# A change to a kernel

A Trainium2 kernel in Tile for eight cores. Each change is traced through the code before it is run; then its result is given, and at the end why.

## The inputs

From the reference program:

~~~python
kernel_name = 'mk_adaln_d1_jaxref_r8_71baa8'
_drawn_inputs = setup_float32
def setup_float32(seed: int=0):
    np.random.seed(seed)
    _w = jnp.asarray
    def _L0_attn_setup():
        import jax, jax.numpy as jnp
        import numpy as np
        HIDDEN = 256
        KEY = 256
        EPS = 1e-05
        key = jax.random.key(0)
        k1, k2, k3 = jax.random.split(key, 3)
        B, S = (4, 256)
        x = jax.random.normal(k1, (B, S, HIDDEN), dtype=jnp.float32)
        bq = 1.0 / np.sqrt(HIDDEN)
        qkv = jax.random.uniform(k2, (HIDDEN, KEY * 3), minval=-bq, maxval=bq, dtype=jnp.float32)
        bo = 1.0 / np.sqrt(KEY)
        o_proj = jax.random.uniform(k3, (KEY, HIDDEN), minval=-bo, maxval=bo, dtype=jnp.float32)
        gamma = jnp.ones((HIDDEN,), dtype=jnp.float32)
        beta = jnp.zeros((HIDDEN,), dtype=jnp.float32)
        return {'x': x, 'qkv': qkv, 'o_proj': o_proj, 'gamma': gamma, 'beta': beta}
    _L0_attn_in = _L0_attn_setup()
    def _L0_ffn_setup():
        import jax, jax.numpy as jnp
        import numpy as np
        TOP_K = 4
        key = jax.random.key(0)
        ks = jax.random.split(key, 8)
        B, S, D, E, H, HS = (2, 256, 256, 16, 128, 512)
        scaled = lambda k, shape, fan: jax.random.normal(k, shape, jnp.float32) * fan ** (-0.5)
        return {'x': jax.random.normal(ks[0], (B, S, D), jnp.float32), 'w_router': scaled(ks[1], (D, E), D), 'we1': scaled(ks[2], (E, D, H), D), 'we3': scaled(ks[3], (E, D, H), D), 'we2': scaled(ks[4], (E, H, D), H), 'ws1': scaled(ks[5], (D, HS), D), 'ws3': scaled(ks[6], (D, HS), D), 'ws2': scaled(ks[7], (HS, D), HS)}
    _L0_ffn_in = _L0_ffn_setup()
    _L0_c = _w((lambda *s: np.random.randn(*s).astype(np.float32) * 0.05)(2, 256))
    _L0_wmod = _w((lambda *s: np.random.randn(*s).astype(np.float32) * 0.05)(256, 6 * 256) * 256 ** (-0.5))
    _d = {'L0_attn_x': _L0_attn_in['x'], 'L0_attn_qkv': _L0_attn_in['qkv'], 'L0_attn_o_proj': _L0_attn_in['o_proj'], 'L0_attn_gamma': _L0_attn_in['gamma'], 'L0_attn_beta': _L0_attn_in['beta'], 'L0_ffn_w_router': _L0_ffn_in['w_router'], 'L0_ffn_we1': _L0_ffn_in['we1'], 'L0_ffn_we3': _L0_ffn_in['we3'], 'L0_ffn_we2': _L0_ffn_in['we2'], 'L0_ffn_ws1': _L0_ffn_in['ws1'], 'L0_ffn_ws3': _L0_ffn_in['ws3'], 'L0_ffn_ws2': _L0_ffn_in['ws2'], 'L0_c': _L0_c, 'L0_wmod': _L0_wmod}
    _x0 = _d['L0_attn_x']
    _d['L0_attn_x'] = jax.random.normal(jax.random.fold_in(jax.random.key(0), 1), (2, 1024, 256), dtype=_x0.dtype)
    del _x0
    return _d
def setup_float32(seed=0):
    import zlib
    import numpy as np
    out = dict(_drawn_inputs(seed))
    spreads = {'L0_attn_gamma': (1.0, 0.6), 'L0_attn_beta': (0.0, 0.8)}
    factors = {'L0_attn_qkv': 5.127,
     'L0_attn_o_proj': 5.288,
     'L0_ffn_w_router': 3.585,
     'L0_ffn_we1': 3.366,
     'L0_ffn_we3': 3.273,
     'L0_ffn_we2': 3.227,
     'L0_ffn_ws1': 7.321,
     'L0_ffn_ws3': 6.899,
     'L0_ffn_ws2': 6.845}
    for name, (base, spread) in spreads.items():
        noise = np.random.default_rng([zlib.crc32(name.encode()), seed]).standard_normal(out[name].shape)
        drawn = base * np.exp(spread * noise) if base else spread * noise
        out[name] = jnp.asarray(drawn.astype(out[name].dtype))
    for name, factor in factors.items():
        out[name] = (out[name] * factor).astype(out[name].dtype)
    return out
def setup_inputs():
    return {k: jnp.asarray(v).astype(jnp.bfloat16) for k, v in setup_float32(0).items()}
~~~

## The kernel

This version passes the check below. Lines that stand in the diff are not repeated here, as marked.

~~~python
# ... lines 1 to 14 stand in the diff
def input_shard_spec():
    return {"L0_attn_x": ("core_a", None, None), "L0_c": ("core_a", None)}
def mask_table():
    t = np.zeros((4, 128, 512), np.float32)
    p = np.arange(128)
    for j in range(4):
        for m in range(4):
            ok = (j ^ m) <= j
            bad = (p[None, :] > p[:, None]) | ((p[None, :] == p[:, None]) & (not ok))
            t[j, :, 128 * m : 128 * m + 128] = np.where(bad, NEG, 0.0)
    return t.astype(ml_dtypes.bfloat16)
# ... lines 26 to 33 stand in the diff
def kernel(tc, ins, outs):
    nc = tc.nc
    out = outs[0]
    x = ins["L0_attn_x"]
# ... lines 38 to 53 stand in the diff
        tc.psum_pool(name="ps", bufs=1) as pp,
    ):
        s.preload_act_table_set("natural_log_exp_and_others")
        T = lambda shape, dt, name: sb.tile(shape, dt, name=name)
        PB = lambda name: pp.tile([128, 512], F32, name=name, tag="b", bufs=6)
        PH = lambda name, dt=F16: pp.tile([128, 1024], dt, name=name, tag="b", bufs=6)
        cT = T([128, 2], BF, "cT")
        s.dma_start(out=cT[:], in_=ins["L0_c"][0].rearrange("(k c) -> k c", c=2))
# ... lines 62 to 68 stand in the diff
        wmod = T([128, 2, 1536], BF, "wmod")
        wmv = ins["L0_wmod"].rearrange("(k c) n -> k c n", c=2)
        s.dma_start(out=wmod[:, :, 0:512], in_=wmv[:, :, 0:512])
        ident = T([128, 128], BF, "ident")
        s.dma_start(out=ident[:], in_=ident_d[:, :])
        qkv = T([128, 2, 768], BF, "qkv")
        sy.dma_start(out=qkv[:], in_=ins["L0_attn_qkv"].rearrange("(c k) n -> k c n", c=2))
        gb_ = T([128, 2, 2], BF, "gb_")
        sy.dma_start(out=gb_[:, 0], in_=ins["L0_attn_gamma"].rearrange("(c k) -> k c", c=2))
        sy.dma_start(out=gb_[:, 1], in_=ins["L0_attn_beta"].rearrange("(c k) -> k c", c=2))
        wo = T([128, 2, 256], BF, "wo")
        sy.dma_start(out=wo[:], in_=ins["L0_attn_o_proj"].rearrange("(c k) n -> k c n", c=2))
        sy.dma_start(out=wmod[:, :, 512:1536], in_=wmv[:, :, 512:1536])
        wr = T([128, 2, 16], BF, "wr")
        ws1 = T([128, 2, 512], BF, "ws1")
        ws3 = T([128, 2, 512], BF, "ws3")
        ws2 = T([128, 4, 256], BF, "ws2")
        w1 = T([128, 16, 2, 128], BF, "w1")
# ... lines 87 to 182 stand in the diff
            for w in range(3):
                tp = PH("wtp", BF)
                tv = tp[:, 0:512].rearrange("p (b d) -> p b d", b=2)
                for b in range(2):
                    for c in range(2):
                        t.transpose(
                            tv[:, b, 128 * c : 128 * c + 128],
                            qkv[:, c, 256 * w + 128 * b : 256 * w + 128 * b + 128], ident[:],
                        )
                s.activation(wT[:, w], tv, AF.Copy)
            mm = T([128, 2, 256], F16, "mm")
            mp = PB("mp")
            mpv = mp[:].rearrange("p (c e) -> p c e", c=2)
            for c in range(2):
                for b in range(2):
                    t.matmul(mpv[:, c], lhsT=wT[:, 0, b, 128 * c : 128 * c + 128], rhs=wT[:, 1, b], start=b == 0, stop=b == 1)
            for c in range(2):
                s.activation(mm[:, c], mpv[:, c], AF.Copy, scale=gbf[:, 0, c : c + 1])
            bps = PB("bps")
            for i, off in enumerate((0, 512)):
                for b in range(2):
                    for c in range(2):
                        t.matmul(
                            bps[:, 2 * i + b : 2 * i + b + 1],
                            lhsT=qkv[:, c, off + 128 * b : off + 128 * b + 128], rhs=gb_[:, 1, c : c + 1],
# ... lines 208 to 214 stand in the diff
                    t.matmul(
# ... lines 216 to 241 stand in the diff
                    t.matmul(psg[:, 256 * i : 256 * i + 256], lhsT=scB[:, c], rhs=wmod[:, c, off : off + 256], start=c == 0, stop=c == 1)
            gg = T([128, 2, 256], F32, "gg")
            gs = T([128, 512], F32, "gs")
            gab = T([128, 512], F32, "gab")
            s.activation(gab[:], psg[:], AF.Abs, scale=2.0)
# ... lines 247 to 296 stand in the diff
                for c in range(2):
                    t.matmul(
                        sp[:].rearrange("p (m i) -> p m i", m=4), lhsT=qT[:, c, 128 * qt : 128 * qt + 128],
                        rhs=zT[:, :, kh, c], start=c == 0, stop=c == 1 and not masked,
# ... lines 301 to 317 stand in the diff
                    i = 0
                    for idx, kh in parts:
                        for m in range(4):
# ... lines 321 to 360 stand in the diff
            m8 = T([128, 2, 8], F32, "m8")
            nm = T([128, 2], F32, "nm")
            lr = T([128, 2, 20], F32, "lr")
            ex = T([128, 2, 2, 16], F32, "ex")
# ... lines 365 to 371 stand in the diff
                    t.matmul(rp[:, 0:16], lhsT=h2[:, k, c], rhs=wr[:, c], start=c == 0, stop=c == 1)
                v.tensor_copy(lg[:, k, 0:16], rp[:, 0:16])
                v.max(m8[:, k], lg[:, k, 0:16])
# ... lines 375 to 428 stand in the diff
                        dst = phys_of(arm, 0)
# ... lines 430 to 443 stand in the diff
~~~

## The check

Each version is built for the chip and then run in the instruction-level simulator with its race detector on. The run must end, and the outputs must be finite and agree with the reference within bounds. A version can fail by a data race, a semaphore race, a deadlock, NaN or inf, wrong values, a read of memory that it has not written, or a refusal by the build. The simulator fills memory that was never written with NaN and refuses most reads of bytes that still belong to an earlier tile. Tile gives a tile its slot at its first write; tiles of one tag take their slots in the order in which the code first writes them, while other ready work may be reordered; a deadlock over slots is found when the kernel is built. The race detector takes semaphore waits and drains, with what follows from them, as order. Queue order serves between TensorE's matmuls and transposes, except in the row-tile case below; on another engine it does not order a compute instruction's write after an earlier compute instruction's read, whatever the distance. It also counts as data races, when nothing orders them, two engines on one PSUM bank and 32-partition quadrant, reads included; two matmuls from different row tiles of one tiling mode into one bank and quadrant; and two Pool instructions in which different Q7 cores both read or both write the same 16 partitions, the cores being counted from each operand's start partition. A wait on an engine's compute instruction covers its earlier compute instructions. Most reads of SBUF or PSUM bytes last written under another tensor's name are refused, padding included.

## Change 1, to the kernel above

~~~diff
--- before.py
+++ after.py
@@ -1,14 +1,15 @@
 import ml_dtypes
 import numpy as np
+import concourse.bass as bass
 from concourse import mybir
 from concourse.libnrt import PhysicalAddress, get_dma_mask_from_physical, logical_to_physical_core_id
 BF = mybir.dt.bfloat16
 F16 = mybir.dt.float16
 F32 = mybir.dt.float32
-I32 = mybir.dt.int32
 AF = mybir.ActivationFunctionType
 ALU = mybir.AluOpType
 AX = mybir.AxisListType
+ENG = mybir.EngineType
 NEG = -1e30
 EPS = 1e-5
 NARM = 512
@@ -26,8 +27,10 @@
 def phys_of(arm, rank):
     lg = arm.logical - arm.logical % 8 + rank
     return logical_to_physical_core_id(lg, arm.node_id_4, trn_type="TRN2")
-def engines(src, dst, n):
-    free = get_dma_mask_from_physical(src, dst)
+def engines(src, dsts, n):
+    free = 0xFFFF
+    for d in dsts:
+        free &= get_dma_mask_from_physical(src, d)
     mine = [e for e in range(16) if free >> e & 1][:n]
     assert len(mine) == n
     return sum(1 << e for e in mine)
@@ -38,16 +41,13 @@
     v, s, t, g, sy = nc.vector, nc.scalar, nc.tensor, nc.gpsimd, nc.sync
     ident_d = nc.inline_tensor(np.eye(128).astype(ml_dtypes.bfloat16), name="ident_tab")
     mask_d = nc.inline_tensor(mask_table(), name="mask_tab")
-    def after(inst, dep, why):
-        tc.add_manual_dep(
-            inst.ins, dep.ins.name,
-            mybir.DependencyInfo(mybir.DependencyClass.Sync, mybir.DependencyReason.DATA), reason=why,
-        )
-    def behind(inst, dep, why):
-        tc.add_manual_dep(
-            inst.ins, dep.ins.name,
-            mybir.DependencyInfo(mybir.DependencyClass.NoSync, mybir.DependencyReason.DATA), reason=why,
-        )
+    cw_d = [nc.dram_tensor(f"cw_dram{k}", [16, 128], BF) for k in range(2)]
+    def dep(inst, on, cls, why):
+        tc.add_manual_dep(inst.ins, on.ins.name, mybir.DependencyInfo(cls, mybir.DependencyReason.DATA), reason=why)
+    def after(inst, on, why):
+        dep(inst, on, mybir.DependencyClass.Sync, why)
+    def behind(inst, on, why):
+        dep(inst, on, mybir.DependencyClass.NoSync, why)
     with (
         tc.sbuf_pool(name="sb", bufs=1) as sb,
         tc.sbuf_pool(name="wk", bufs=3) as wk,
@@ -62,7 +62,7 @@
         xq = T([128, 2, 256], BF, "xq")
         xv = x[0].rearrange("(k p j) d -> j p k d", p=128, j=4)
         masks = T([128, 512], BF, "masks")
-        for arm in tc.SwitchCoreId([mybir.EngineType.SP], n=128):
+        for arm in tc.SwitchCoreId([ENG.SP], n=128):
             j = arm.logical % 4
             sy.dma_start(out=xq[:], in_=xv[j])
             sy.dma_start(out=masks[:], in_=mask_d[j])
@@ -87,96 +87,73 @@
         w3 = T([128, 16, 2, 128], BF, "w3")
         w2 = T([128, 16, 256], BF, "w2")
         sy.dma_start(out=wr[:], in_=ins["L0_ffn_w_router"].rearrange("(k c) n -> k c n", c=2))
-        sy.dma_start(out=ws1[:], in_=ins["L0_ffn_ws1"].rearrange("(k c) n -> k c n", c=2))
-        sy.dma_start(out=ws3[:], in_=ins["L0_ffn_ws3"].rearrange("(k c) n -> k c n", c=2))
-        sy.dma_start(out=ws2[:], in_=ins["L0_ffn_ws2"].rearrange("(n p) d -> p n d", p=128))
         fin = T([128, 8, 2, 256], BF, "fin")
         g.memset(fin[:], 0.0)
         zT = T([128, 4, 2, 2, 128], F16, "zT")
         zn = T([128, 4, 2, 256], F16, "zn")
         eps = T([128, 1], F32, "eps")
+        one = T([128, 1], F32, "one")
+        lg = T([128, 2, 20], F32, "lg")
         v.memset(eps[:], EPS)
-        one = T([128, 1], F32, "one")
         v.memset(one[:], 1.0)
-        e1 = T([128, 2], F32, "e1")
-        s.activation(e1[:], cT[:], AF.Exp, scale=-1.0)
-        v.tensor_scalar(e1[:], e1[:], 1.0, None, op0=ALU.add)
-        v.reciprocal(e1[:], e1[:])
-        scT = T([128, 2], BF, "scT")
-        v.tensor_tensor(scT[:], e1[:], cT[:], op=ALU.mult)
-        scB = T([128, 2, 128], BF, "scB")
-        v.tensor_copy(scB[:], scT[:].unsqueeze(2).to_broadcast([128, 2, 128]))
-        ps0 = PB("ps0")
-        for c in range(2):
-            t.matmul(ps0[:], lhsT=scB[:, c], rhs=wmod[:, c, 0:512], start=c == 0, stop=c == 1)
-        c1 = T([128, 256], F16, "c1")
-        sa = T([128, 256], F16, "sa")
-        s.activation(c1[:], ps0[:, 256:512], AF.Identity, bias=one[:])
-        s.activation(sa[:], ps0[:, 0:256], AF.Copy)
-        st = T([128, 2, 6], F32, "st")
-        mv = T([128, 2, 2], F32, "mv")
-        rs = T([128, 2], F32, "rs")
-        xm = T([128, 2, 256], F16, "xm")
-        h = T([128, 2, 256], F16, "h")
-        st2 = T([128, 2, 6], F32, "st2")
-        mv2 = T([128, 2, 2], F32, "mv2")
-        rs2 = T([128, 2], F32, "rs2")
-        nb2 = T([128, 2], F32, "nb2")
-        id16 = T([128, 128], F16, "id16")
-        g.tensor_copy(id16[:], ident[:])
-        def rstd(dst, var):
-            s.activation(dst, var, AF.Ln, bias=eps[:])
-            return s.activation(dst, dst, AF.Exp, scale=-0.5)
-        for k in range(2):
-            v.bn_stats(st[:, k], xq[:, k])
-            v.bn_aggr(mv[:, k], st[:, k])
-        for k in range(2):
-            rstd(rs[:, k : k + 1], mv[:, k, 1:2])
-        for k in range(2):
-            v.scalar_tensor_tensor(xm[:, k], xq[:, k], mv[:, k, 0:1], c1[:], op0=ALU.subtract, op1=ALU.mult)
-        for k in range(2):
-            v.scalar_tensor_tensor(h[:, k], xm[:, k], rs[:, k : k + 1], sa[:], op0=ALU.mult, op1=ALU.add)
-            v.bn_stats(st2[:, k], h[:, k])
-            v.bn_aggr(mv2[:, k], st2[:, k])
-        for k in range(2):
-            rstd(rs2[:, k : k + 1], mv2[:, k, 1:2])
+        v.memset(lg[:], NEG)
         with tc.collective(
-            replica_groups=[list(range(8))], shared_outs=[zT[:, 1:4], zn[:, 1:4], fin[:, 1:8]], sems=4
+            replica_groups=[list(range(8))], shared_outs=[zT[:, 1:4], zn[:, 1:4], fin[:, 1:8]], sems=6
         ) as cc:
-            zsem, fsem = cc.sems[0:2], cc.sems[2:4]
-            evacs = []
+            zsem, fsem = cc.sems[0:4], cc.sems[4:6]
+            e1 = T([128, 2], F32, "e1")
+            scT = T([128, 2], BF, "scT")
+            scB = T([128, 2, 128], BF, "scB")
+            s.activation(e1[:], cT[:], AF.Exp, scale=-1.0)
+            v.tensor_scalar(e1[:], e1[:], 1.0, None, op0=ALU.add)
+            v.reciprocal(e1[:], e1[:])
+            v.tensor_tensor(scT[:], e1[:], cT[:], op=ALU.mult)
+            v.tensor_copy(scB[:], scT[:].unsqueeze(2).to_broadcast([128, 2, 128]))
+            ps0 = PB("ps0")
+            for c in range(2):
+                t.matmul(ps0[:], lhsT=scB[:, c], rhs=wmod[:, c, 0:512], start=c == 0, stop=c == 1)
+            c1 = T([128, 256], F16, "c1")
+            sa = T([128, 256], F16, "sa")
+            s.activation(c1[:], ps0[:, 256:512], AF.Identity, bias=one[:])
+            s.activation(sa[:], ps0[:, 0:256], AF.Copy)
+            st = T([128, 2, 6], F32, "st")
+            mv = T([128, 2, 2], F32, "mv")
+            rs = T([128, 2], F32, "rs")
+            xm = T([128, 2, 256], F16, "xm")
+            h = T([128, 2, 256], F16, "h")
+            st2 = T([128, 2, 6], F32, "st2")
+            mv2 = T([128, 2, 2], F32, "mv2")
+            rs2 = T([128, 2], F32, "rs2")
+            id16 = T([128, 128], F16, "id16")
+            g.tensor_copy(id16[:], ident[:])
+            def rstd(dst, var):
+                s.activation(dst, var, AF.Ln, bias=eps[:])
+                return s.activation(dst, dst, AF.Exp, scale=-0.5)
+            for k in range(2):
+                v.bn_stats(st[:, k], xq[:, k])
+                v.bn_aggr(mv[:, k], st[:, k])
+                rstd(rs[:, k : k + 1], mv[:, k, 1:2])
+            v.scalar_tensor_tensor(xm[:, 0], xq[:, 0], mv[:, 0, 0:1], c1[:], op0=ALU.subtract, op1=ALU.mult)
+            v.scalar_tensor_tensor(h[:, 0], xm[:, 0], rs[:, 0:1], sa[:], op0=ALU.mult, op1=ALU.add)
+            v.bn_stats(st2[:, 0], h[:, 0])
+            v.bn_aggr(mv2[:, 0], st2[:, 0])
+            rstd(rs2[:, 0:1], mv2[:, 0, 1:2])
+            v.scalar_tensor_tensor(xm[:, 1], xq[:, 1], mv[:, 1, 0:1], c1[:], op0=ALU.subtract, op1=ALU.mult)
             v.tensor_scalar(zn[:, 0, 0], h[:, 0], mv2[:, 0, 0:1], rs2[:, 0:1], op0=ALU.subtract, op1=ALU.mult)
-            v.scalar_tensor_tensor(nb2[:, 0:1], mv2[:, 1, 0:1], -1.0, rs2[:, 1:2], op0=ALU.mult, op1=ALU.mult)
-            s.activation(zn[:, 0, 1], h[:, 1], AF.Identity, bias=nb2[:, 0:1], scale=rs2[:, 1:2])
-            for k in range(2):
+            v.scalar_tensor_tensor(h[:, 1], xm[:, 1], rs[:, 1:2], sa[:], op0=ALU.mult, op1=ALU.add)
+            v.bn_stats(st2[:, 1], h[:, 1])
+            v.bn_aggr(mv2[:, 1], st2[:, 1])
+            rstd(rs2[:, 1:2], mv2[:, 1, 1:2])
+            v.tensor_scalar(zn[:, 0, 1], h[:, 1], mv2[:, 1, 0:1], rs2[:, 1:2], op0=ALU.subtract, op1=ALU.mult)
+            def z_transpose(k):
                 ztp = PH("ztp")
                 for c in range(2):
                     t.transpose(ztp[:, 128 * c : 128 * c + 128], zn[:, 0, k, 128 * c : 128 * c + 128], id16[:])
-                evacs.append(v.tensor_copy(zT[:, 0, k], ztp[:, 0:256].rearrange("p (c i) -> p c i", c=2)))
-            for arm in tc.SwitchCoreId([mybir.EngineType.Pool], n=NARM):
-                r = arm.logical % 8
-                me = arm.pa.phys
-                for buf, sem in ((zT, zsem[0]), (zn, zsem[1])):
-                    for m in range(1, 4):
-                        dst = phys_of(arm, r ^ m)
-                        pa = PhysicalAddress.from_phys(dst)
-                        cc.remote_dma(
-                            buf[:, m], buf[:, 0], remote_sem=sem, pid=pa.pnc, routing_id=pa.rid,
-                            dma_engine_mask=engines(me, dst, 16),
-                        )
-            cc.wait_inc(zsem[0], 48, acquire=[zT[:, 1:4]])
-            cc.wait_inc(zsem[1], 48, acquire=[zn[:, 1:4]])
-            for q in range(2):
-                es = slice(8 * q, 8 * q + 8)
-                for w, nm in ((w1, "L0_ffn_we1"), (w3, "L0_ffn_we3")):
-                    d = sy.dma_start(out=w[:, es], in_=ins[nm][es].rearrange("e (k c) h -> k e c h", c=2))
-                    after(d, evacs[1], "weights behind the exchange")
-                d = sy.dma_start(out=w2[:, es], in_=ins["L0_ffn_we2"][es].rearrange("e h d -> h e d"))
-                after(d, evacs[1], "weights behind the exchange")
+                return v.tensor_copy(zT[:, 0, k], ztp[:, 0:256].rearrange("p (c i) -> p c i", c=2))
             gbf = T([128, 2, 2], F32, "gbf")
-            v.tensor_copy(gbf[:], gb_[:])
+            g.tensor_copy(gbf[:], gb_[:])
             gk = T([128, 2], F32, "gk")
-            v.tensor_scalar(gk[:], gbf[:, 0], 1.0 / 16.0, None, op0=ALU.mult)
+            g.tensor_scalar(gk[:], gbf[:, 0], 1.0 / 16.0, None, op0=ALU.mult)
             wo16 = T([128, 2, 256], F16, "wo16")
             g.tensor_copy(wo16[:], wo[:])
             wT = T([128, 3, 2, 256], F16, "wT")
@@ -208,7 +185,7 @@
                             start=c == 0, stop=c == 1,
                         )
             bqv = T([128, 4], F16, "bqv")
-            v.tensor_copy(bqv[:], bps[:, 0:4])
+            s.activation(bqv[:], bps[:, 0:4], AF.Copy)
             qbp = PB("qbp")
             for c in range(2):
                 for b in range(2):
@@ -216,26 +193,41 @@
                         qbp[:, c : c + 1], lhsT=wT[:, 1, b, 128 * c : 128 * c + 128], rhs=bqv[:, b : b + 1],
                         start=b == 0, stop=b == 1,
                     )
+            evacs = [z_transpose(k) for k in range(2)]
+            for arm in tc.SwitchCoreId([ENG.Pool], n=NARM):
+                r = arm.logical % 8
+                me = arm.pa.phys
+                to = [phys_of(arm, r ^ m) for m in range(1, 4)]
+                for i, (buf, k) in enumerate(((zT, 0), (zT, 1), (zn, 0), (zn, 1))):
+                    dsts = []
+                    for m in range(1, 4):
+                        pa = PhysicalAddress.from_phys(to[m - 1])
+                        dsts.append(bass.Dst(buf[:, m, k], rid=pa.rid, pnc=pa.pnc, write_sem=zsem[i].sem))
+                    cc.remote_dma_fused(
+                        [bass.RemoteDMATransfer(dma_engine_mask=engines(me, to, 16), srcs=[buf[:, 0, k]], dsts=dsts)]
+                    )
+            for i, (buf, k) in enumerate(((zT, 0), (zT, 1), (zn, 0), (zn, 1))):
+                cc.wait_inc(zsem[i], 48, acquire=[buf[:, 1:4, k]])
+            def weights(o, i):
+                after(sy.dma_start(out=o, in_=i), evacs[1], "weights behind the exchange")
+            weights(ws1[:], ins["L0_ffn_ws1"].rearrange("(k c) n -> k c n", c=2))
+            weights(ws3[:], ins["L0_ffn_ws3"].rearrange("(k c) n -> k c n", c=2))
+            for q in range(2):
+                es = slice(8 * q, 8 * q + 8)
+                for w, nm in ((w1, "L0_ffn_we1"), (w3, "L0_ffn_we3")):
+                    weights(w[:, es], ins[nm][es].rearrange("e (k c) h -> k e c h", c=2))
+            weights(ws2[:], ins["L0_ffn_ws2"].rearrange("(n p) d -> p n d", p=128))
+            weights(w2[:], ins["L0_ffn_we2"].rearrange("e h d -> h e d"))
             qb = T([128, 2], F32, "qb")
             v.tensor_tensor(qb[:], qbp[:, 0:2], gk[:], op=ALU.mult)
-            bvB = T([128, 2, 128], F16, "bvB")
-            v.tensor_copy(bvB[:], bqv[:, 2:4].unsqueeze(2).to_broadcast([128, 2, 128]))
-            bvp = PB("bvp")
-            for b in range(2):
-                t.matmul(bvp[:, 0:256], lhsT=bvB[:, b], rhs=wo16[:, b], start=b == 0, stop=b == 1)
-            bvo = T([128, 256], F32, "bvo")
-            s.activation(bvo[:], bvp[:, 0:256], AF.Copy)
             qT = T([128, 2, 256], F16, "qT")
             for k in range(2):
                 qp = PB("qp")
                 for c in range(2):
                     for d in range(2):
                         t.matmul(qp[:, 128 * c : 128 * c + 128], lhsT=mm[:, d, 128 * c : 128 * c + 128], rhs=zT[:, 0, k, d], start=d == 0, stop=d == 1)
-                for c in range(2):
-                    s.activation(
-                        qT[:, c, 128 * k : 128 * k + 128], qp[:, 128 * c : 128 * c + 128], AF.Identity,
-                        bias=qb[:, c : c + 1], scale=gk[:, c : c + 1],
-                    )
+                s.activation(qT[:, 0, 128 * k : 128 * k + 128], qp[:, 0:128], AF.Identity, bias=qb[:, 0:1], scale=gk[:, 0:1])
+                v.tensor_scalar(qT[:, 1, 128 * k : 128 * k + 128], qp[:, 128:256], gk[:, 1:2], qb[:, 1:2], op0=ALU.mult, op1=ALU.add)
             psg = PB("psg")
             for i, off in enumerate((512, 1280)):
                 for c in range(2):
@@ -247,50 +239,54 @@
             v.tensor_scalar(gs[:], psg[:], 0.0, 0.5, op0=ALU.is_ge, op1=ALU.subtract)
             v.scalar_tensor_tensor(gg[:].rearrange("p i n -> p (i n)"), gab[:], 0.5, gs[:], op0=ALU.max, op1=ALU.mult)
             ga, gbm = gg[:, 0], gg[:, 1]
+            vo = T([128, 2, 256], F16, "vo")
+            vp = PB("vp")
+            vpv = vp[:].rearrange("p (c e) -> p c e", c=2)
+            for c in range(2):
+                for b in range(2):
+                    t.matmul(vpv[:, c], lhsT=wT[:, 2, b, 128 * c : 128 * c + 128], rhs=wo16[:, b], start=b == 0, stop=b == 1)
+            for c in range(2):
+                v.scalar_tensor_tensor(vo[:, c], vpv[:, c], gbf[:, 0, c : c + 1], ga, op0=ALU.mult, op1=ALU.mult)
+            bvB = T([128, 2, 128], F16, "bvB")
+            g.tensor_copy(bvB[:], bqv[:, 2:4].unsqueeze(2).to_broadcast([128, 2, 128]))
+            bvp = PB("bvp")
+            for b in range(2):
+                t.matmul(bvp[:, 0:256], lhsT=bvB[:, b], rhs=wo16[:, b], start=b == 0, stop=b == 1)
+            bvo = T([128, 256], F32, "bvo")
+            s.activation(bvo[:], bvp[:, 0:256], AF.Copy)
             psb = PB("psb")
             for i, off in enumerate((768, 1024)):
-                for cc_ in range(2):
+                for c_ in range(2):
                     for c in range(2):
                         t.matmul(
-                            psb[:, 2 * i + cc_ : 2 * i + cc_ + 1],
-                            lhsT=wmod[:, c, off + cc_ : off + 256 : 2], rhs=scT[:, c : c + 1],
+                            psb[:, 2 * i + c_ : 2 * i + c_ + 1],
+                            lhsT=wmod[:, c, off + c_ : off + 256 : 2], rhs=scT[:, c : c + 1],
                             start=c == 0, stop=c == 1,
                         )
             sbc = T([128, 2, 2], F32, "sbc")
-            v.tensor_copy(sbc[:, 0], psb[:, 0:2])
-            v.tensor_scalar(sbc[:, 1], psb[:, 2:4], 1.0, None, op0=ALU.add)
-            vo = T([128, 2, 256], F16, "vo")
-            vp = PB("vp")
-            vpv = vp[:].rearrange("p (c e) -> p c e", c=2)
-            for c in range(2):
-                for b in range(2):
-                    t.matmul(vpv[:, c], lhsT=wT[:, 2, b, 128 * c : 128 * c + 128], rhs=wo16[:, b], start=b == 0, stop=b == 1)
-            for c in range(2):
-                v.scalar_tensor_tensor(vo[:, c], vpv[:, c], gbf[:, 0, c : c + 1], ga, op0=ALU.mult, op1=ALU.mult)
+            s.activation(sbc[:, 0], psb[:, 0:2], AF.Copy)
+            s.activation(sbc[:, 1], psb[:, 2:4], AF.Identity, bias=one[:])
             base = T([128, 2, 256], F32, "base")
             for k in range(2):
                 g.tensor_tensor(base[:, k], h[:, k], bvo[:], op=ALU.add)
                 g.tensor_tensor(base[:, k], base[:, k], ga, op=ALU.mult)
                 g.tensor_tensor(base[:, k], base[:, k], xq[:, k], op=ALU.add)
-            sel = T([128, 16, 128], BF, "sel")
-            g.tensor_copy(sel[:], ident[:, 0:16].unsqueeze(2).to_broadcast([128, 16, 128]))
-            cwb = T([128, 2, 128], BF, "cwb")
-            g.memset(cwb[:], 0.0)
-            lg = T([128, 2, 20], F32, "lg")
-            v.memset(lg[:], NEG)
-            mx = T([128, 3], F32, "mx")
-            nmx = T([128, 2], F32, "nmx")
+            rgb = T([128, 256], F32, "rgb")
+            v.reciprocal(rgb[:], gbm)
+            nmx = T([128, 4], F32, "nmx")
             sm = T([128, 3], F32, "sm")
             rsum = T([128, 2], F32, "rsum")
             pn = T([128, 3, 4, 128], F16, "pn")
             pT = T([128, 3, 4, 128], F16, "pT")
             x1 = T([128, 2, 256], F32, "x1")
-            x1h = T([128, 2, 256], F16, "x1h")
+            x1g = T([128, 2, 256], F16, "x1g")
             st3 = T([128, 2, 6], F32, "st3")
             mv3 = T([128, 2, 2], F32, "mv3")
+            rs3 = T([128, 2], F32, "rs3")
             oT = T([128, 2, 2, 128], F16, "oT")
             xh = T([128, 2, 256], F16, "xh")
             h2 = T([128, 2, 2, 128], BF, "h2")
+            last_exp = []
             def scores(idx, qt, kh):
                 sp = PB("sp")
                 masked = qt == kh
@@ -301,17 +297,16 @@
                     )
                 if masked:
                     t.matmul(sp[:], lhsT=ident[:], rhs=masks[:], start=False, stop=True)
-                v.reduce_max(mx[:, idx : idx + 1], sp[:], axis=AX.X)
+                v.reduce_max(nmx[:, idx : idx + 1], sp[:], axis=AX.X, negate=True)
                 return sp
-            last_exp = []
-            def exps(idx, k, sp):
-                s.activation(pn[:, idx].rearrange("p m i -> p (m i)"), sp[:], AF.Exp, bias=nmx[:, k : k + 1], accum_out=sm[:, idx : idx + 1])
+            def exps(idx, bias, sp):
+                s.activation(pn[:, idx].rearrange("p m i -> p (m i)"), sp[:], AF.Exp, bias=bias, accum_out=sm[:, idx : idx + 1])
             def p_tr(idx):
                 tp = PH("ptp")
                 for m in range(4):
                     t.transpose(tp[:, 128 * m : 128 * m + 128], pn[:, idx, m], id16[:])
                 v.tensor_copy(pT[:, idx].rearrange("p m i -> p (m i)"), tp[:, 0:512])
-            def attn_out(k, parts):
+            def pv(k, parts):
                 op = PB("op")
                 n = 4 * len(parts)
                 for c in range(2):
@@ -321,40 +316,41 @@
                             t.matmul(op[:, 128 * c : 128 * c + 128], lhsT=zn[:, m, kh, 128 * c : 128 * c + 128], rhs=pT[:, idx, m], start=i == 0, stop=i == n - 1)
                             i += 1
                 s.activation(oT[:, k].rearrange("p c i -> p (c i)"), op[:, 0:256], AF.Copy)
+            def proj(k):
                 pr = PB("pr")
                 for c in range(2):
                     t.matmul(pr[:, 0:256], lhsT=oT[:, k, c], rhs=vo[:, c], start=c == 0, stop=c == 1)
                 v.scalar_tensor_tensor(x1[:, k], pr[:, 0:256], rsum[:, k : k + 1], base[:, k], op0=ALU.mult, op1=ALU.add)
                 v.bn_stats(st3[:, k], x1[:, k])
                 v.bn_aggr(mv3[:, k], st3[:, k])
-                rs3 = wk.tile([128, 1], F32, name="rs3", tag="rs3")
-                last_exp.append(rstd(rs3[:], mv3[:, k, 1:2]))
-                v.tensor_scalar(xh[:, k], x1[:, k], mv3[:, k, 0:1], rs3[:], op0=ALU.subtract, op1=ALU.mult)
+                last_exp.append(rstd(rs3[:, k : k + 1], mv3[:, k, 1:2]))
+                v.tensor_scalar(xh[:, k], x1[:, k], mv3[:, k, 0:1], rs3[:, k : k + 1], op0=ALU.subtract, op1=ALU.mult)
+            def ln2(k):
                 hp = PH("hp")
                 for c in range(2):
                     t.transpose(hp[:, 128 * c : 128 * c + 128], xh[:, k, c:256:2], id16[:])
                 s.activation(h2[:, k, 0], hp[:, 0:128], AF.Identity, bias=sbc[:, 0, 0:1], scale=sbc[:, 1, 0:1])
                 v.tensor_scalar(h2[:, k, 1], hp[:, 128:256], sbc[:, 1, 1:2], sbc[:, 0, 1:2], op0=ALU.mult, op1=ALU.add)
-                g.tensor_copy(x1h[:, k], x1[:, k])
+                g.tensor_tensor(x1g[:, k], x1[:, k], rgb[:], op=ALU.mult)
             sp0 = scores(0, 0, 0)
-            v.tensor_scalar(nmx[:, 0:1], mx[:, 0:1], -1.0, None, op0=ALU.mult)
-            exps(0, 0, sp0)
-            p_tr(0)
-            v.reciprocal(rsum[:, 0:1], sm[:, 0:1])
+            exps(0, nmx[:, 0:1], sp0)
             sp1 = scores(1, 1, 0)
             sp2 = scores(2, 1, 1)
-            mm1 = T([128, 1], F32, "mm1")
-            v.tensor_tensor(mm1[:], mx[:, 1:2], mx[:, 2:3], op=ALU.max)
-            v.tensor_scalar(nmx[:, 1:2], mm1[:], -1.0, None, op0=ALU.mult)
-            exps(1, 1, sp1)
-            exps(2, 1, sp2)
+            v.tensor_tensor(nmx[:, 3:4], nmx[:, 1:2], nmx[:, 2:3], op=ALU.min)
+            p_tr(0)
+            exps(1, nmx[:, 3:4], sp1)
+            exps(2, nmx[:, 3:4], sp2)
+            v.reciprocal(rsum[:, 0:1], sm[:, 0:1])
+            pv(0, [(0, 0)])
             p_tr(1)
+            proj(0)
             p_tr(2)
             ss = T([128, 1], F32, "ss")
             v.tensor_tensor(ss[:], sm[:, 1:2], sm[:, 2:3], op=ALU.add)
             v.reciprocal(rsum[:, 1:2], ss[:])
-            attn_out(0, [(0, 0)])
-            attn_out(1, [(1, 0), (2, 1)])
+            pv(1, [(1, 0), (2, 1)])
+            ln2(0)
+            proj(1)
             silu_tab = s.preload_act_table_set("silu_and_others")
             for i in last_exp:
                 behind(silu_tab, i, "the last exponential")
@@ -365,7 +361,10 @@
             en = T([128, 2, 2, 16], F32, "en")
             cw = T([128, 2, 16], F32, "cw")
             cs = T([128, 2], F32, "cs")
-            cwT = T([128, 2, 128], BF, "cwT")
+            cwb = T([128, 2, 16], BF, "cwb")
+            cwT = T([16, 2, 128], BF, "cwT")
+            cwe = T([128, 2, 16, 128], BF, "cwe")
+            gt = T([128, 2, 5, 512], BF, "gt")
             def router(k):
                 rp = PB("rp")
                 for c in range(2):
@@ -375,54 +374,53 @@
                 v.tensor_scalar(nm[:, k : k + 1], m8[:, k, 0:1], -0.5, None, op0=ALU.mult)
                 v.memset(m8[:, k, 4:8], NEG)
                 v.match_replace(lr[:, k], m8[:, k], lg[:, k], 2 * NEG)
-                behind(s.activation(ex[:, k, 0], lg[:, k, 0:16], AF.Tanh, bias=nm[:, k : k + 1], scale=0.5), silu_tab, 'table')
-                behind(s.activation(ex[:, k, 1], lr[:, k, 0:16], AF.Tanh, bias=nm[:, k : k + 1], scale=0.5), silu_tab, 'table')
+                behind(s.activation(ex[:, k, 0], lg[:, k, 0:16], AF.Tanh, bias=nm[:, k : k + 1], scale=0.5), silu_tab, "table")
+                behind(s.activation(ex[:, k, 1], lr[:, k, 0:16], AF.Tanh, bias=nm[:, k : k + 1], scale=0.5), silu_tab, "table")
                 v.tensor_scalar(en[:, k], ex[:, k], -1.0, 1.0, op0=ALU.mult, op1=ALU.add)
                 v.reciprocal(en[:, k], en[:, k])
                 v.scalar_tensor_tensor(en[:, k], ex[:, k], 1.0, en[:, k], op0=ALU.add, op1=ALU.mult)
                 v.tensor_tensor(cw[:, k], en[:, k, 0], en[:, k, 1], op=ALU.subtract)
                 v.reduce_sum(cs[:, k : k + 1], cw[:, k], axis=AX.X)
                 v.reciprocal(cs[:, k : k + 1], cs[:, k : k + 1])
-                v.tensor_scalar(cwb[:, k, 0:16], cw[:, k], cs[:, k : k + 1], 0.8, op0=ALU.mult, op1=ALU.mult)
+                v.tensor_scalar(cwb[:, k], cw[:, k], cs[:, k : k + 1], 0.8, op0=ALU.mult, op1=ALU.mult)
+            def spread(k):
                 ctp = PH("ctp", BF)
-                t.transpose(ctp[:, 0:128], cwb[:, k], ident[:])
-                v.tensor_copy(cwT[:, k], ctp[:, 0:128])
-            def experts(k):
-                acc = pp.tile([128, 512], F32, name="acc", tag="acc", bufs=2)
-                for blk in range(5):
-                    ap_, bp_ = PB("ap_"), PB("bp_")
+                t.transpose(ctp[0:16, 0:128], cwb[:, k], ident[:])
+                v.tensor_copy(cwT[:, k], ctp[0:16, 0:128])
+                sy.dma_start(out=cw_d[k][:, :], in_=cwT[:, k])
+                sy.dma_start(
+                    out=cwe[:, k].rearrange("p e i -> p (e i)"),
+                    in_=cw_d[k][:, :].rearrange("e i -> (e i)").unsqueeze(0).to_broadcast([128, 2048]),
+                )
+            def up(k, blk):
+                ap_, bp_ = PB("ap_"), PB("bp_")
+                for ps, sw, ew in ((ap_, ws1, w1), (bp_, ws3, w3)):
                     for o in range(4):
                         e = 4 * (blk - 1) + o
                         for c in range(2):
-                            lw = ws1[:, c, 128 * o : 128 * o + 128] if blk == 0 else w1[:, e, c]
-                            t.matmul(ap_[:, 128 * o : 128 * o + 128], lhsT=lw, rhs=h2[:, k, c], start=c == 0, stop=c == 1)
-                    for o in range(4):
-                        e = 4 * (blk - 1) + o
-                        for c in range(2):
-                            lw = ws3[:, c, 128 * o : 128 * o + 128] if blk == 0 else w3[:, e, c]
-                            t.matmul(bp_[:, 128 * o : 128 * o + 128], lhsT=lw, rhs=h2[:, k, c], start=c == 0, stop=c == 1)
-                    sl = wk.tile([128, 512], BF, name="sl", tag="sl")
-                    behind(s.activation(sl[:], ap_[:], AF.Silu), silu_tab, 'table')
-                    gt = wk.tile([128, 512], BF, name="gt", tag="gt")
-                    if blk == 0:
-                        v.scalar_tensor_tensor(gt[:], bp_[:], 0.2, sl[:], op0=ALU.mult, op1=ALU.mult)
-                        router(k)
-                    else:
-                        wp_ = PB("wp_")
-                        for o in range(4):
-                            t.matmul(wp_[:, 128 * o : 128 * o + 128], lhsT=sel[:, 4 * (blk - 1) + o], rhs=cwT[:, k], start=True, stop=True)
-                        cwe = wk.tile([128, 512], BF, name="cwe", tag="cwe")
-                        s.activation(cwe[:], wp_[:], AF.Copy)
-                        tg = wk.tile([128, 512], BF, name="tg", tag="tg")
-                        v.tensor_tensor(tg[:], bp_[:], sl[:], op=ALU.mult)
-                        v.tensor_tensor(gt[:], tg[:], cwe[:], op=ALU.mult)
-                    for o in range(4):
-                        w = ws2[:, o] if blk == 0 else w2[:, 4 * (blk - 1) + o]
-                        t.matmul(acc[:, 0:256], lhsT=gt[:, 128 * o : 128 * o + 128], rhs=w, start=blk == 0 and o == 0, stop=blk == 4 and o == 3)
-                y = wk.tile([128, 256], F16, name="y", tag="y")
-                v.tensor_tensor(y[:], acc[:, 0:256], gbm, op=ALU.mult)
-                v.tensor_tensor(fin[:, 0, k], y[:], x1h[:, k], op=ALU.add)
-                for arm in tc.SwitchCoreId([mybir.EngineType.Pool], n=NARM):
+                            lw = sw[:, c, 128 * o : 128 * o + 128] if blk == 0 else ew[:, e, c]
+                            t.matmul(ps[:, 128 * o : 128 * o + 128], lhsT=lw, rhs=h2[:, k, c], start=c == 0, stop=c == 1)
+                sl = wk.tile([128, 512], BF, name="sl", tag="sl")
+                behind(s.activation(sl[:], ap_[:], AF.Silu), silu_tab, "table")
+                if blk == 0:
+                    v.scalar_tensor_tensor(gt[:, k, 0], bp_[:], 0.2, sl[:], op0=ALU.mult, op1=ALU.mult)
+                else:
+                    v.tensor_tensor(gt[:, k, blk], bp_[:], sl[:], op=ALU.mult)
+            accs = [pp.tile([128, 512], F32, name="acc", tag="acc", bufs=2) for _ in range(2)]
+            def down(k, blk):
+                if blk:
+                    v.tensor_tensor(
+                        gt[:, k, blk], gt[:, k, blk],
+                        cwe[:, k, 4 * blk - 4 : 4 * blk].rearrange("p e i -> p (e i)"), op=ALU.mult,
+                    )
+                for o in range(4):
+                    w = ws2[:, o] if blk == 0 else w2[:, 4 * (blk - 1) + o]
+                    t.matmul(accs[k][:, 0:256], lhsT=gt[:, k, blk, 128 * o : 128 * o + 128], rhs=w, start=blk == 0 and o == 0, stop=False)
+                if blk == 4:
+                    t.matmul(accs[k][:, 0:256], lhsT=id16[:], rhs=x1g[:, k], start=False, stop=True)
+            def send(k):
+                v.tensor_tensor(fin[:, 0, k], accs[k][:, 0:256], gbm, op=ALU.mult)
+                for arm in tc.SwitchCoreId([ENG.Pool], n=NARM):
                     r = arm.logical % 8
                     me = arm.pa.phys
                     if r:
@@ -430,14 +428,36 @@
                         pa = PhysicalAddress.from_phys(dst)
                         cc.remote_dma(
                             fin[:, r, k], fin[:, 0, k], remote_sem=fsem[k], pid=pa.pnc, routing_id=pa.rid,
-                            dma_engine_mask=engines(me, dst, 8),
+                            dma_engine_mask=engines(me, [dst], 8),
                         )
                     else:
                         cc.wait_inc(fsem[k], 56, acquire=[fin[:, 1:8, k]])
-            experts(0)
             ov = out.rearrange("b (k p j) d -> p b k j d", p=128, j=4)
-            for b in range(2):
-                sy.dma_start(out=ov[:, b, 0], in_=fin[:, 4 * b : 4 * b + 4, 0])
-            experts(1)
-            for b in range(2):
-                sy.dma_start(out=ov[:, b, 1], in_=fin[:, 4 * b : 4 * b + 4, 1])
+            def store(k):
+                for b in range(2):
+                    sy.dma_start(out=ov[:, b, k], in_=fin[:, 4 * b : 4 * b + 4, k])
+            up(0, 0)
+            router(0)
+            up(0, 1)
+            ln2(1)
+            up(0, 2)
+            up(0, 3)
+            spread(0)
+            up(0, 4)
+            up(1, 0)
+            router(1)
+            up(1, 1)
+            up(1, 2)
+            down(0, 0)
+            up(1, 3)
+            spread(1)
+            down(1, 0)
+            up(1, 4)
+            for blk in range(1, 5):
+                down(0, blk)
+            send(0)
+            for blk in range(1, 5):
+                down(1, blk)
+            store(0)
+            send(1)
+            store(1)
~~~

### Trace

1. The hunks, in order.
 - Imports: `bass` and `ENG` come in, `I32` goes.
 - `engines` takes a list of destinations and ANDs their masks.
 - `cw_d`: two DRAM tensors of [16,128] BF. `after` and `behind` are rebuilt over `dep`.
 - ws1/ws3/ws2 loads move later. `lg` and its memset move earlier. The collective opens earlier, with `sems=6`.
 - LN1 is interleaved per k. `zn[:, 0, 1]` moves to the Vector engine.
 - gbf and gk move to Pool, bqv to ScalarE.
 - The exchange becomes four fused sends on four semaphores, placed after the weight products.
 - qT is split over two engines. vo, bvB/bvp and sbc move. `rgb` is new.
 - nmx becomes [128,4] with `negate=True`. `attn_out` becomes `pv`, `proj` and `ln2`. x1g replaces x1h.
 - Experts become `up`, `spread`, `down`, `send`, `store`. cwe and gt live in `sb`, and tag `acc` is written by `down`.

2. Names. Is a removed name still read? The diff and the printed lines contain no later `I32`, `sel`, `x1h`, `mx`, `mm1` or `nb2`. `dep` has parameter `on`, and its callers pass instructions; `z_transpose` returns the copy, so `evacs[1]` is an instruction. Closed.

3. Engine masks. `engines(me, to, 16)` asserts 16 common engines. The old code asserted `engines(me, dst, 16)` for each of the same three destinations r^1, r^2 and r^3, so each mask had all 16 bits and their AND has 16. The fin sends pass `[dst]` with 8, which gives the old mask.

4. Exchange counts. For i=0, each core sends `zT[:, 0, 0]` to slot m of core r^m, for m=1, 2, 3. A receiver gets three transfers on `zsem[0]`, 16 increments each: 48, the value waited for. i=1 is `zT` k=1, and i=2 and i=3 are `zn`. Slot m at a receiver holds the data of rank own^m, as before.
 Source and destination are both [128,2,128] for zT and [128,256] for zn. The acquires `buf[:, 1:4, k]` for k=0 and 1 together cover both shared regions. `scores` reads `zT[:, :, kh, c]` and `pv` reads `zn[:, m, kh, ...]`, with slots 1 to 3 of each inside an acquired part. That a fused transfer posts one increment per engine per destination rests on the builder; the Trainium skill does not describe that call.

5. Can cores wait on each other? Sends need zT[:,0] and zn[:,0], which need ident, qkv, LN1 and id16. None of these reads a slot 1 to 3, so a send of the exchange never depends on an arrival in those slots. The Pool work ahead (id16, gbf, gk, wo16) needs only local loads. The fin memset is still written before the collective opens.

6. Moved loads. ws1, ws3 and ws2 are first read in `up(·,0)` and `down(·,0)`, after their DMAs in code order. `after` ties them to `evacs[1]`, which depends on no such load. w2 is now loaded whole: "e h d -> h e d" over 16 experts gives [128,16,256], matching the tile.

7. Pool operands. gbf, gk, bvB and x1g have SBUF inputs and outputs only. bqv is written by ScalarE from PSUM before Pool reads it. All start at partition 0, so each Q7 core keeps its own 16 partitions. Legal.

8. Values before the scores. qT c=1 is qp·gk+qb, the same affine as ScalarE's scale and bias, with both scalars fp32. The two readers share the bank of `qp`. The Trainium skill calls simultaneous reads by two engines a collision even on disjoint columns, but Tile's bank tracker serialises two engines on one bank within a tensor. sbc[:,1] is psb+1 through the bias `one`. LN1's k=1 uses (h−mean)·rs, equal to the old bias form.

9. Softmax. nmx[:,0:3] receives the negated maxima; min of nmx1 and nmx2 is −max(mx1, mx2), stored in column 3. Both exps of k=1 use column 3, so their sums add consistently. If `negate` meant max of the negated input, the exponent would be wrong; a negated result is the natural reading of a flag on a reduction, and the old −1 product was removed for it.

10. PSUM slots. Tag b has 6 and acc 2, eight banks. First-write order in attention: sp0, sp1, sp2, ptp0, op0, ptp1, pr0, ptp2, op1, hp0, pr1. exps(1) and exps(2) need both sp1 and sp2, adjacent in order. Every other tile is drained without a later tile. In `up`, bp_ drains through sl, which needs ap_ just before. Does Silu wait on something behind ap_? It waits on silu_tab, which waits on the rstd of pr1, written earlier. `ln2(1)` after `up(0,1)` needs xh, written earlier. ctp needs router output, earlier still. acc is first written by down(0,0), then down(1,0): no third tile. No cycle.

11. Activation tables. Every score Exp feeds pv and proj and so precedes a `last_exp`; silu_tab follows both. ln2(1) may run after the switch, but uses Identity only; the Trainium skill names identity among fillers present in every set. Silu and Tanh are queued behind silu_tab.

12. Router weights. `cwb[:, k]` is [128,16], all 16 columns written, so no memset is missing. The transpose writes ctp[0:16,0:128] and the copy reads exactly that. cwT is [16,2,128]; 16×128 goes to `cw_d[k]`; the reload flattens to 2048 and repeats it on 128 partitions, so cwe[p,e,i] is the weight of expert e, token i. For blk 1 the slice is experts 0 to 3, for blk 4 it is 12 to 15; gt columns are 128·o+i with e=4(blk−1)+o. They match. A repeated source is permitted.

13. Is the reload ordered after the store to DRAM? Both are issued on `sy`, but the Trainium skill says two DMAs on one queue are not ordered; a semaphore wait is needed. No `after` stands between them. Tile's dependency hook records read-after-write on what each instruction accesses and generates all semaphores. Both APs name the same `cw_d[k]`, with full overlap, and each k has its own tensor. If plain DRAM tensors are tracked as tiles are, a wait is emitted. This is the least certain point: the printed lines show no explicit order.

14. Expert sums. gt has a separate region per (k, blk), no reuse. down(0,1..4) multiplies gt in place by cwe, on the engine that wrote it, before the matmuls. start is set only at blk 0, o 0. Groups of k=0 and k=1 are open together but in separate acc banks, so no first matmul clears the other's bits. The last matmul is id16ᵀ·x1g, both fp16, stop=True, into columns 0:256.

15. The residual. acc = moe + x1/gbm; times gbm gives moe·gbm + x1, the old result. Can rgb be infinite? gab=|2x|, max with 0.5, times ±0.5: |gbm| ≥ 0.25, so |rgb| ≤ 4. fp16 holds 4·x1 comfortably. ln2(1) writes x1g[:,1] before down(1,4).

16. Sends and stores. fsem still gets 7×8=56 on rank 0. send(0) precedes store(0), send(1) precedes store(1), and the acquires cover fin[:,1:8,k]. New SBUF: gt 10,240 bytes and cwe 8,192, against sel 4,096 and the removed work tiles; growth is small.

17. Weighing. No count, shape, slot order or formula fails. The riskiest access is the broadcast reload of `cw_d[k]`; Tile's read-after-write tracking on the shared name is what closes it, with a DRAM race the fallback failure. The fused send's increments come next. The forecast is a pass.

Verdict before the run: it passes the check (chance of passing: 77 in 100).

### Result

The version passed the check.

## Why change 1 passed

A near version read memory that it had not written, or went out of bounds:

~~~text
concourse.bass_interp.WorkerFailure: Worker process crashed during simulation: 3 (exit code 1), 4 (exit code 1), 5 (exit code 1), 6 (exit code 1), 7 (exit code 1), 8 (exit code 1)
Worker 3 raised RuntimeError: Attempt to read data for sbuf tensor rgb_2626 (id: 57) accessed memory that's uninitialized
(The other workers' errors are in this exception's `raised`, and on stderr.)
~~~

From that version to this one:

~~~diff
--- before.py
+++ after.py
@@ -125,5 +125,4 @@
             mv2 = T([128, 2, 2], F32, "mv2")
             rs2 = T([128, 2], F32, "rs2")
-            nb2 = T([128, 2], F32, "nb2")
             id16 = T([128, 128], F16, "id16")
             g.tensor_copy(id16[:], ident[:])
@@ -274,4 +273,5 @@
                 g.tensor_tensor(base[:, k], base[:, k], xq[:, k], op=ALU.add)
             rgb = T([128, 256], F32, "rgb")
+            v.reciprocal(rgb[:], gbm)
             nmx = T([128, 4], F32, "nmx")
             sm = T([128, 3], F32, "sm")
@@ -352,5 +352,4 @@
             ln2(0)
             proj(1)
-            v.reciprocal(rgb[:], gbm)
             silu_tab = s.preload_act_table_set("silu_and_others")
             for i in last_exp:
~~~

The place most easily broken is the new tile `rgb`. `ln2` reads it on Pool: `g.tensor_tensor(x1g[:, k], x1[:, k], rgb[:], op=ALU.mult)`. The first call, `ln2(0)`, stands before `proj(1)`.

In the near version the only write, `v.reciprocal(rgb[:], gbm)`, stood after `proj(1)`. The read in `ln2(0)` therefore came earlier in the code than the write. Tile draws its dependencies from the accesses in traced order, so no edge could make that read wait for a later write. The run reported `rgb_2626` as "memory that's uninitialized", the tile that those lines leave unwritten at that point.

The passing version writes `rgb` right after its tile call, before the scores and before both `ln2` calls. Its input is ready there: `ga, gbm = gg[:, 0], gg[:, 1]` follows the write of `gg`. The Pool read is then an ordinary read after a Vector write, and Tile supplies the semaphore. The value is sound too, since `gg` has magnitude at least 0.25, so the reciprocal is at most 4.

The deciding rule, that for most reads what is read of a tile must be written in the code before that read, comes from the check and the message; the dependency tracking is Tile's. The pass covers the simulator only; a chip was not run.

The trace in hindsight. The forecast was right, but the trace never tested the order that broke the near version. Step 15 bounds `rgb` ("so |rgb| ≤ 4") and places the write of `x1g[:,1]`, yet does not ask whether `rgb` is written before `ln2(0)`. Step 17 ranks the `cw_d[k]` reload as riskiest instead. 

Step 13 rested on Tile tracking plain DRAM tensors, step 4 on the increments of the fused send, and step 9 on the meaning of `negate=True`. The pass settles these three for the simulator: no race was reported, the waits of 48 were met and the values agreed. Step 2 could search only the printed lines for leftover names; the build's success closes that.

To carry over. When a change adds a tile that a helper function reads but does not write, find the helper's first call that reads it, not its definition, and check that what that call reads of the tile is written before that call in the code.
